# A change to a kernel

A Trainium2 kernel in raw Bass. Each change is traced through the code before it is run; then its result is given, and at the end why.

## The inputs

From the reference program:

~~~python
kernel_name = 'mk_conv_attn_hybrid_d2_conv_nchw128_r2_6cfd5d'
~~~

The reference program's inputs, by name, type and shape:

~~~text
x: float32 [2, 64, 32, 32]
L0_conv_Wq: float32 [64, 64]
L0_conv_bq: float32 [64]
L0_conv_Wk: float32 [64, 64]
L0_conv_bk: float32 [64]
L0_conv_Wv: float32 [64, 64]
L0_conv_bv: float32 [64]
L0_conv_Wo: float32 [64, 64]
L0_conv_bo: float32 [64]
L0_conv_gn_w: float32 [64]
L0_conv_gn_b: float32 [64]
L1_attn_v_matrix: float32 [4, 8, 1, 64, 64]
L1_attn_q_matrix: float32 [4, 8, 1, 64, 64]
L1_ffn_router_w: float32 [64, 8]
L1_ffn_router_b: float32 [8]
L1_ffn_expert_w: float32 [8, 64, 64]
L1_ffn_expert_b: float32 [8, 64]
~~~

## The kernel

This version passes the check below. Parts that the changes do not touch are left out, as marked.

~~~python
from contextlib import ExitStack
from concourse import mybir
ALU = mybir.AluOpType
ACT = mybir.ActivationFunctionType
AX_X = mybir.AxisListType.X
AX_XY = mybir.AxisListType.XY
AX_XYZ = mybir.AxisListType.XYZ
F32 = mybir.dt.float32
F32R = mybir.dt.float32r
BF16 = mybir.dt.bfloat16
U32 = mybir.dt.uint32
P = 128
B = 2
C = 64
N = 1024
H = 8
DH = C // H
NH = 512
HALVES = N // NH
TT = N // P
QB = 256
QT = QB // P
PP = H // 2
BLOCKS = [(b, pp, qh) for b in range(B) for pp in range(PP) for qh in range(HALVES)]
UNITS = TT * len(BLOCKS)
HT = NH // P
VW = 32
LAYERS = 4
NHEAD = 8
E = 8
SCALE = float(DH) ** -0.5
EPS = 1e-5
PARTS = 3
HG = 4
MAX_ROW = 96
SPLIT = 2
OPERAND_LOADS = 10
COMBOS = SPLIT * SPLIT
HEAD_AT = 64
TOP_ROW = COMBOS * DH
HALF_ROWS = 64
SCORE_ROWS = TOP_ROW + SPLIT
CHUNKS = (("q", 0), ("k", 0), ("k", 1), ("q", 1))
BY_POOL_CHUNK = 3
WARM_COLS = 256
SMALL_BANK = 3
FIRST_IDLE = 30
TOGETHER = 2
RUNS = UNITS // TOGETHER
RUNS_OF = TT // TOGETHER
PAIRS_OF = 2 * TOGETHER
PHASE = 3
VALUES_LAG = 4
MAX_BANKS = 4
ROWS_AHEAD = 3
LEAD = TT + 2
CATCH_UP = (0, 1)
V_TILES = {2: (0, 1), 5: (1, 3), 6: (3, 5), 7: (5, 7), 8: (7, 8)}
FILL = 8
DIRECT = 2
NORM_LAG = 3
NORM_GROUPS = ((0, 5), (5, 10), (10, 13))
TOKEN_RING = 10
NORM_AFTER = 5
LAST = len(BLOCKS) - 1
LATE = LAST - 2
ATTN_T_BANKS = (6, 0, 4)
ST_BANKS = (4, 5, 6)
WIDE_BANKS = (0, 4, 2)
WIDE_SMALL = 6
PV_BANK = 7
P_RING = 8
IN_REST = 10
IN_GATES = 12
PROJ_BANKS = (1, 3, 2)
CEN_BANKS = (0, 2, 4, 5)
QUARTER = N // P // 4
LN1_ORDER = (2, 3, 0, 1)
PIECES = ((0, 4), (4, 6), (6, 8))
YT_BANKS = (6, 7, 0, 1)
GT_BANKS = (2, 5)
GB_BANKS = (3, 4, 0, 1, 5, 2)
MOE_BANKS = (6, 7)
OUT_PIECES = ((0, NH), (NH, NH + QB), (NH + QB, N))
MOE = [(c, b, k) for c in range(2) for k in range(E // 2) for b in range(B)]
BY_POOL = [i for i in range(B, len(MOE) - B) if i % 3 == 2]
BY_DVE = [i for i in range(len(MOE)) if i not in BY_POOL]
SCALED = 6
def conv_attn_hybrid_kernel(nc, x, wqk, sel, wv, wo, cols, bv_row, vt, q_pairs, router, expw, expb, rb_row, consts, cbf, ones, out):
    with ExitStack() as ctx:
        def sb(name, shape, dt=F32):
            return ctx.enter_context(nc.sbuf_tensor(name, shape, dt))
        def sem(name):
            return ctx.enter_context(nc.semaphore(name))
        parts_dram = nc.dram_tensor("parts_scratch", (B, SPLIT, P, N), F32, kind="Internal").ap()
        psum = ctx.enter_context(nc.psum_tensor("psum", [P, 8, 512], F32))
# ... lines 97 to 111 left out
        expw_sb = sb("expw_sb", [P, E // 2, C])
# ... lines 113 to 120 left out
        select = cbf_sb[:, 1:, :]
# ... lines 122 to 143 left out
        yt2 = spare_q[:, 2 * N:4 * N].rearrange("p (b n) -> p b n", b=B)
        res = spare_q[:, 4 * N:5 * N]
        scaled = spare_q[:, 5 * N:5 * N + SCALED * NH].rearrange("p (i n) -> p i n", n=NH)
        spare = probs[:].rearrange("p u j n -> p (u j n)").rearrange("p (a n) -> p a n", n=N)
        t1, z_t, t2 = (spare[:, i, :] for i in range(1, 4))
# ... lines 149 to 182 left out
        gate_t = sb("gate_t", [P, N], BF16)
# ... lines 184 to 194 left out
        S = {n: sem(n) for n in names}
# ... lines 196 to 198 left out
        def max_jobs(g):
            start = LEAD + TOGETHER * (g + sum(e < g for e in CATCH_UP))
            return [v for v in range(start, start + TOGETHER * (1 + (g in CATCH_UP))) if v < UNITS]
        def rep_rows(tile, w, i):
            return tile[:, w, HEAD_AT * i:HEAD_AT * i + TOP_ROW].rearrange("p (r d) -> p r d", d=DH)
        def head_weights(w, i):
            return (wqk_sb[:, 0:1, :].rearrange("p o (d v) -> p o d v", d=DH)[:, :, :, w * H + i]
                    .broadcast_to([P, COMBOS, DH]))
        def head_units(w, i):
            return (ident.rearrange("p (o d v) -> p o d v", o=1, d=DH)[:, :, :, w * H + i]
                    .broadcast_to([P, COMBOS, DH]))
        def max_of(v):
            blk, k = divmod(v, TT)
            return blk, k // 2, 1 - k % 2
        def scores_of(g):
            a, b = TOGETHER * g, TOGETHER * g + 1
            return [(a, 0), (b, 0), (a, 1), (b, 1)] if max_jobs(g) else [(a, 0), (a, 1), (b, 0), (b, 1)]
        def ends_phase(p):
            return p % PHASE == PHASE - 1
        def phase_end_from(p):
            return p + (PHASE - 1 - p) % PHASE
        FIRST_WIDE = min(g for g in range(RUNS) if not max_jobs(g))
        WIDE_PAIR = PAIRS_OF * FIRST_WIDE
# ... lines 222 to 230 left out
        def rows_pair(blk):
            return phase_end_from(PAIRS_OF * (RUNS_OF * blk - ROWS_AHEAD) + PAIRS_OF - 1)
        def output_pair(blk):
            return block_done[blk] + 2 * PHASE
        def small_jobs(p):
            jobs = []
            if p == phase_end_from(PAIRS_OF * (RUNS_OF - 1) - 1):
                jobs.append(("max_r", 1, 0))
            jobs += [("out_t", blk, 0) for blk in block_done if blk < LATE and output_pair(blk) == p]
            jobs += [("max_t", blk, 0) for blk in range(DIRECT, LAST) if rows_pair(blk) == p]
            return jobs
        ST_JOBS = [("max_r", 0, 0)]
# ... lines 243 to 254 left out
        def st_banks(q):
            kind, n, _ = ST_JOBS[q]
            if kind == "unit":
                bank = WIDE_BANKS[(n - first_wide) % len(WIDE_BANKS)]
                return (bank, bank + 1)
            return (ST_BANKS[q % len(ST_BANKS)],)
        def st_before(q):
            return max((p for p in range(q) if set(st_banks(p)) & set(st_banks(q))), default=-1)
        copies_behind = {}
        for blk in range(LATE):
            g, i = divmod(block_done[blk], PAIRS_OF)
            copies_behind[st_index["scores", *scores_of(g)[i]]] = blk
        def divided_at(blk):
            return [(first, end) for first, end in NORM_GROUPS if end - 1 + NORM_LAG == blk]
        def exp_of(u, h):
            return st_index["unit", u, 0] if u >= first_wide else st_index["scores", u, h]
        block = ctx.enter_context(nc.Block())
        @block.sync
        def _(sp):
            sp.dma_start(x_sb[:, 0:NH], x[:, 0:NH]).then_inc(S["in_x0"], 16)
            sp.dma_start(consts_sb[:, 0, :], consts[:, 0:P]).then_inc(S["in_eye"], 16)
            sp.dma_start(cols_sb[:], cols).then_inc(S["in_cols"], 16)
            sp.dma_start(x_sb[:, NH:], x[:, NH:]).then_inc(S["in_x1"], 16)
            sp.dma_start(wv_sb[:], wv).then_inc(S["in_v"], 16)
            sp.dma_start(bv_sb[:], bv_row).then_inc(S["in_bv"], 16)
            sp.dma_start(wqk_sb[:, 1, :], wqk[:, 1, :]).then_inc(S["in_wqk1"], 16)
            def ones_rows(b):
                sp.wait_ge(S["fill_ready"], 1)
                sp.wait_ge(S["padded"], 2 * (b + 1))
                slots = slice(1, PP) if b == 0 else slice(PP, B * PP)
                for i in range(2):
                    at = HEAD_AT * i + TOP_ROW
                    sp.dma_start(kop[at:at + SPLIT, slots, :].rearrange("p a (c n) -> p (a c) n", n=NH).bitcast(F32),
                                 fill[:, 0:1, :].broadcast_to([SPLIT, HALVES * (slots.stop - slots.start), NH])
                                 ).then_inc(S["in_fill"], 16)
            def store_parts(b):
                sp.wait_ge(S[f"parts{b}"], HALVES)
                for s in range(SPLIT):
                    sp.dma_start(parts_dram[b, s, :, :], part[s][:, b, :]).then_inc(parts_out[b], 16)
            def operands(slot):
                b, pp = divmod(slot, PP)
                sp.wait_ge(parts_out[b], 16 * SPLIT)
                rows = parts_dram[b].rearrange("s (d v) n -> (s d) v n", d=DH)
                for i in range(2):
                    q, k = 2 * pp + i, H + 2 * pp + i
                    for op, v, at, first, size in ((qop, q, 0, 0, 2 * DH), (kop, k, 0, 0, 2 * DH),
                                                   (qop, q, 2 * DH, 0, 2 * DH), (kop, k, 2 * DH, DH, DH),
                                                   (kop, k, 3 * DH, 0, DH)):
                        to = HEAD_AT * i + at
                        sp.dma_start(op[to:to + size, slot, :].bitcast(F32),
                                     rows[first:first + size, v, :]).then_inc(ops_in[slot], 16)
            def max_rows(i):
                b, pp, qh = BLOCKS[i]
                sp.wait_ge(S["st_done"], st_index["max_t", i, 0] + 1)
                for h in range(2):
                    at = HEAD_AT * h + TOP_ROW
                    sp.dma_start(qop[at:at + SPLIT, b * PP + pp, qh * NH:(qh + 1) * NH].bitcast(F32),
                                 max_row[h * SPLIT * HT:(h + 1) * SPLIT * HT, i % 2, :]).then_inc(mrow_in[i % 2], 16)
# ... lines 313 to 350 left out
            for n, (first, end) in enumerate(OUT_PIECES):
                sp.wait_ge(S["out_done"], n + 1)
                sp.dma_start(out[:, first:end], res[:, first:end]).then_inc(S["out_written"], 16)
            sp.wait_ge(S["out_written"], 16 * len(OUT_PIECES))
        @block.tensor
        def _(pe):
# ... lines 357 to 360 left out
            def rep_constants():
                pe.wait_ge(S["eye_rep_ready"], 2)
                pe.wait_ge(S["k_units_ready"], 2)
                pe.wait_ge(S["in_cols"], 16)
                for w in range(2):
                    last = nc.tensor.matmul(psum[:, SMALL_BANK, w:w + 1], eye_rep[:, w, :], cols_sb[:, 0:1],
                                            start=True, stop=True, skip_group_check=True)
                last.then_inc(S["small_full"], 1)
# ... lines 369 to 377 left out
            def queries_and_keys(b, hf, bank):
                return nc.tensor.matmul(psum[:, bank, :], wqk_sb[:, b, :], x_sb[:, hf * NH:(hf + 1) * NH],
                                        start=True, stop=True)
            def half_queries_and_keys(hf, c):
                return nc.tensor.matmul(psum[:, 4 + hf, c * QB:(c + 1) * QB], wqk_sb[:, 0, :],
                                        x_sb[:, hf * NH + c * QB:hf * NH + (c + 1) * QB], start=True, stop=True,
                                        skip_group_check=True)
            def v_tiles(first, end):
                for t in range(first, end):
                    last = nc.tensor.matmul(psum[:, 6 + t // 4, (t % 4) * P:(t % 4 + 1) * P], x_sb[:, t * P:(t + 1) * P],
                                            wv_sb[:], start=True, stop=True, skip_group_check=True)
                    if t % 4 == 3:
                        last.then_inc(S["v_full"], 1)
# ... lines 391 to 412 left out
            def st_free(job):
                q = st_index[job]
                if st_before(q) >= 0:
                    pe.wait_ge(S["st_done"], st_before(q) + 1)
                return st_banks(q)[0]
# ... lines 418 to 445 left out
            def rows_of_max(blk, bank):
                pe.wait_ge(S["max_split"], blk + 1)
                for t in range(HT):
                    last = nc.tensor.matmul(psum[:, bank, t * P:(t + 1) * P], max_wide[:, t, :], ident_r[:],
                                            start=True, stop=True, skip_group_check=True)
                return last
            def first_rows(blk):
                rows_of_max(blk, st_free(("max_r", blk, 0))).then_inc(S["st_full"], 1)
            def fill(bank, at, start):
                for _ in range(FILL):
                    nc.tensor.matmul(psum[:, bank, at:at + P], idle[:, 0:P], idle[:],
                                     start=start, stop=True, skip_group_check=True)
            def maxima_to_rows(blk):
                pe.wait_ge(S["max_split"], blk + 1)
                bank = st_free(("max_t", blk, 0))
                nc.tensor.transpose(psum[0:SPLIT * 2 * HT, bank, 0:P], max_part[:, blk % 2, :, :, :].rearrange("p h s t -> p (h s t)"),
                                    ident).then_inc(S["st_full"], 1)
            def output_to_tokens(blk, bank):
                pe.wait_ge(S["o_copied"], blk + 1)
                for q in range(QT):
                    last = nc.tensor.transpose(psum[:, bank, q * P:(q + 1) * P],
                                               o_sb[:, blk % 2, q * P:(q + 1) * P], ident)
                return last
            def attn_to_channels(i):
                if i == 0:
                    pe.wait_ge(S["slot_free"], HALVES * UNITS)
                    pe.wait_ge(S["normed"], LATE)
                    pe.wait_ge(S["late_normed"], LAST - LATE)
                else:
                    pe.wait_ge(S["last_normed"], 1)
                for q, tile in enumerate(range(*PIECES[i])):
                    last = nc.tensor.transpose(psum[:, ATTN_T_BANKS[i], q * P:(q + 1) * P], attn[:, tile, :, :], ident)
                last.then_inc(S["attn_t_full"], 1)
# ... lines 479 to 499 left out
            def values_until(n):
                while half_units[0] < n:
                    u, first = divmod(half_units[0], 2)
                    end = 2 if first or half_units[0] + 2 <= n else 1
                    values(u, first, end)
                    half_units[0] += end - first
            def small_work(p):
                for kind, blk, _ in small_jobs(p):
                    if kind == "max_r":
                        first_rows(blk)
                    elif kind == "max_t":
                        maxima_to_rows(blk)
                    else:
                        output_to_tokens(blk, st_free((kind, blk, 0))).then_inc(S["st_full"], 1)
            def after_pair(p):
                if p in values_goal:
                    values_until(values_goal[p])
                small_work(p)
            def keep_warm(n, bank):
                for _ in range(n):
                    nc.tensor.matmul(psum[:, bank, 0:WARM_COLS], ident_bf, cbf_sb[:, 1:1 + WARM_COLS // P, :],
                                     start=True, stop=True, skip_group_check=True)
# ... lines 522 to 534 left out
            for v in range(LEAD):
# ... lines 536 to 544 left out
                elif v == 6:
                    pe.wait_ge(S["rep_act"], len(CHUNKS) + 1)
                if v in V_TILES:
                    v_tiles(*V_TILES[v])
# ... lines 549 to 583 left out
            def units(first, end):
                for u in range(first, end):
                    for h in range(2):
                        scores(u, h)
            def late_output(blk):
                if blk == LATE:
                    pe.wait_ge(S["late_row_in"], 2)
                else:
                    pe.wait_ge(S["late_normed"], blk - LATE)
                output_to_tokens(blk, WIDE_SMALL).then_inc(S["late_t_full"], 1)
# ... lines 594 to 624 left out
            def column(bank, left, right, start, stop):
                return nc.tensor.matmul(psum[:, bank, 0:1], left, right, start=start, stop=stop, skip_group_check=True)
            def subtract_mean(i):
                first, end = PIECES[i]
                n = (end - first) * P
                nc.tensor.matmul(psum[:, PROJ_BANKS[i], 0:n], ident, neg_mean[:].broadcast_to([P, n]),
                                 start=False, stop=True, skip_group_check=True).then_inc(S["centred"], 1)
            pe.wait_ge(S["off_avg_ready"], 1)
            for bank in (4, 0):
                column(bank, off_avg, cols_sb[:, 1:2], True, False)
            keep_warm(2, PV_BANK)
            pe.wait_ge(S["mean_ready"], 1)
            column(4, off_avg, mv[:, 0:1], False, True).then_inc(S["off_full"], 1)
            column(0, neg_avg, mv[:, 0:1], False, True).then_inc(S["mean_full"], 1)
            column(5, avg, mv[:, 1:2], True, False)
            pe.wait_ge(S["off_sq_ready"], 1)
            column(5, avg, off_sq[:], False, True).then_inc(S["var_full"], 1)
            pe.wait_ge(S["neg_mean_ready"], 1)
            for i in (1, 2, 0):
# ... lines 644 to 652 left out
            def image(b):
                return slice(b * C, (b + 1) * C)
# ... lines 655 to 660 left out
            def tokens_to_channels(c):
                for t in range(4 * c, 4 * c + 4):
                    last = nc.tensor.transpose(psum[:, PROJ_BANKS[c], (t % 4) * P:(t % 4 + 1) * P], z[:, t, :], ident)
                last.then_inc(S["zt_full"], 1)
            def by_image(bank, left, right):
                for b in range(B):
                    last = nc.tensor.matmul(psum[image(b), bank, 0:C], left[image(b), :], right[image(b), :],
                                            start=True, stop=True, skip_group_check=True)
                return last
            for l in range(LAYERS):
# ... lines 671 to 688 left out
                if l < LAYERS - 1:
                    by_image(6, gram, w_l).then_inc(S["u_full"], 1)
                    by_image(7, w_l, tt_l if l else eye2_sb).then_inc(S["tt_full"], 1)
                    pe.wait_ge(S["u_ready"], l + 1)
                    by_image(5, w_l, u_l).then_inc(S["gram_full"], 1)
# ... lines 694 to 705 left out
            for i in range(4):
                pe.wait_ge(S["t2_ready"], i // 2 + 1 if i < 3 else 3)
                for t in range(QUARTER * i, QUARTER * (i + 1)):
                    last = nc.tensor.matmul(cen2[:, t, 0:P + B * E], t2[:, t * P:(t + 1) * P], cen_rw[:],
# ... lines 710 to 716 left out
                for b in range(B):
                    for t in range(4 * c, 4 * c + 4):
                        last = nc.tensor.transpose(psum[:, YT_BANKS[2 * c + b], (t % 4) * P:(t % 4 + 1) * P],
                                                   y[:, t, b, :, :], ident)
                    last.then_inc(S["yt_full"], 1)
            keep_warm(3, GB_BANKS[0])
            pe.wait_ge(S["logits_read"], 1)
            for c in range(2):
                pe.wait_ge(S["gate_split"], c + 1)
                for t in range(TT // 2):
                    last = nc.tensor.transpose(psum[:, GT_BANKS[c], t * P // 2:(t + 1) * P // 2].bitcast(BF16),
                                               gate_part[:, c * TT // 2 + t, :], ident_bf)
                last.then_inc(S["gt_full"], 1)
            pe.wait_ge(S["gt0_ready"], 1)
            pe.wait_ge(S["expb_split"], 1)
            def gate_bank_free(i):
                if i < len(GB_BANKS) and GB_BANKS[i] in YT_BANKS:
                    pe.wait_ge(S["yt_ready"], YT_BANKS.index(GB_BANKS[i]) + 1)
                if i < len(GB_BANKS) and GB_BANKS[i] == GT_BANKS[1]:
                    pe.wait_ge(S["gt1_ready"], 1)
                if i == len(MOE) // 2:
                    pe.wait_ge(S["gt1_ready"], 1)
                r = i - len(GB_BANKS)
                if r in BY_DVE:
                    pe.wait_ge(S["scaled_dve"], BY_DVE.index(r) + 1)
                elif r >= 0:
                    pe.wait_ge(S["gb_copied"], BY_POOL.index(r) + 1)
            def gates_over_rows(i):
                c, b, k = MOE[i]
                rows = slice(b * HALF_ROWS, (b + 1) * HALF_ROWS)
                nc.tensor.matmul(psum[:, GB_BANKS[i % len(GB_BANKS)], :], select[rows, k, :],
                                 gate_t[rows, c * NH:(c + 1) * NH], start=True, stop=True).then_inc(S["gb_full"], 1)
            def expert_bias(c):
                for s in range(3):
                    nc.tensor.matmul(psum[:, MOE_BANKS[c], :], expb_part[:, s, :],
                                     gate_t[:, c * NH:(c + 1) * NH], start=s == 0, stop=False,
                                     skip_group_check=True)
            def experts(first):
                pair = range(first, first + B)
                for r in pair:
                    if r in BY_DVE:
                        pe.wait_ge(S["scaled_dve"], BY_DVE.index(r) + 1)
                    else:
                        pe.wait_ge(S["scaled_pool"], BY_POOL.index(r) + 1)
                for r in pair:
                    c, b, k = MOE[r]
                    nc.tensor.matmul(psum[b * C:(b + 1) * C, MOE_BANKS[c], :], expw_sb[:, k, :],
                                     scaled[:, r % SCALED, :], start=False, stop=k == E // 2 - 1,
                                     skip_group_check=True).then_inc(S["moe_done"], 1)
            def broadcasts(first, end):
                for i in range(first, end):
                    gate_bank_free(i)
                for i in range(first, end):
                    gates_over_rows(i)
            broadcasts(0, 4)
            expert_bias(0)
            broadcasts(4, SCALED)
            for first in range(0, len(MOE), B):
                if first == len(MOE) // 2:
                    expert_bias(1)
                experts(first)
                broadcasts(first + SCALED, min(first + SCALED + B, len(MOE)))
        @block.gpsimd
        def _(pool):
            nc.gpsimd.memset(eye_rep[:], 0.0).then_inc(S["pool_chain"], 1)
            pool.wait_ge(S["pool_chain"], 1)
            nc.gpsimd.memset(v_aug[:, 0:TT // 2, :, :, :], 0.0).then_inc(S["pool_chain"], 1)
            pool.wait_ge(S["in_eye"], 16)
            for i in range(2):
                nc.gpsimd.tensor_copy(rep_rows(eye_rep, 0, i), head_units(0, i)).then_inc(S["eye_rep_ready"], 1)
            nc.gpsimd.tensor_copy(ident_r[:], ident).then_inc(S["ident_r_ready"], 1)
            nc.gpsimd.memset(max_wide[:].bitcast(U32), 0).then_inc(S["ident_r_ready"], 1)
            nc.gpsimd.memset(v_aug[:, TT // 2:, :, :, :], 0.0).then_inc(S["pool_chain"], 1)
            pool.wait_ge(S["pool_chain"], 3)
# ... lines 791 to 793 left out
            def pad(b):
                slots = slice(1, PP) if b == 0 else slice(PP, B * PP)
                for n, op in enumerate((qop, kop)):
                    nc.gpsimd.memset(op[:, slots, :].bitcast(U32), 0).then_inc(S["padded"], 1)
                    pool.wait_ge(S["padded"], 2 * b + n + 1)
            pad(0)
            for hf in range(HALVES):
                at = slice(hf * NH, (hf + 1) * NH)
                pool.wait_ge(S["parts0_in"], 2 * (hf + 1))
                nc.gpsimd.tensor_tensor(part[1][:, 0, at].bitcast(F32R), rest[:, 0, at], part[0][:, 0, at],
                                        ALU.subtract).then_inc(S["parts0"], 1)
            pool.wait_ge(S["rep_act"], len(CHUNKS) + 1)
            nc.gpsimd.tensor_tensor(qop[:, 0, NH:], rep_q1[:], rep_part[:, BY_POOL_CHUNK, :], ALU.add).then_inc(S["rep_pool"], 1)
            chain = [3]
            def link(ins):
                chain[0] += 1
                ins.then_inc(S["pool_chain"], 1)
                pool.wait_ge(S["pool_chain"], chain[0])
            split_done = {}
            def split(first, parts, rest_, last_inc):
                link(nc.gpsimd.tensor_copy(parts[0], first))
                link(nc.gpsimd.tensor_tensor(rest_, first, parts[0], ALU.subtract))
                link(nc.gpsimd.tensor_copy(parts[1], rest_))
                nc.gpsimd.tensor_tensor(parts[2], rest_, parts[1], ALU.subtract).then_inc(S[last_inc], 1)
                split_done[last_inc] = split_done.get(last_inc, 0) + 1
                pool.wait_ge(S[last_inc], split_done[last_inc])
            def normalize(blk):
                b, pp, qh = BLOCKS[blk]
                pool.wait_ge(S["rden_ready"], blk + 1)
                dst = attn[:, qh * HT:(qh + 1) * HT, b, pp * 2 * DH:(pp + 1) * 2 * DH]
                nc.gpsimd.tensor_tensor(dst.rearrange("p t (h d) -> p t h d", h=2),
                                        o_tok[:, blk % TOKEN_RING, :, 0:DH].rearrange("p (t h) d -> p t h d", h=2),
                                        rden[:, blk % TOKEN_RING, :, :].rearrange("p t (h o) -> p t h o", o=1)
                                        .broadcast_to([P, HT, 2, DH]), ALU.mult).then_inc(S["normed"], 1)
            for blk in range(len(BLOCKS)):
                for first, end in divided_at(blk):
# ... lines 830 to 833 left out
                if blk < DIRECT or blk == LAST:
                    if blk:
                        pool.wait_ge(S["st_full"], st_index["max_r", min(blk, DIRECT) - 1, 0] + 1)
                    value = negmax[:, i, :].rearrange("p (h t o) -> p h t o", h=2, o=1)
                    wide = max_wide[:].rearrange("p t (h a) -> p h t a", h=2)
# ... lines 839 to 850 left out
                if blk == 0:
# ... lines 852 to 854 left out
                    nc.gpsimd.tensor_tensor(v_at, v_at,
                                            bv_sb[:].rearrange("p (o h d) -> p o h d", o=1, d=DH).broadcast_to([P, TT, B * H, DH]),
                                            ALU.add).then_inc(S["v_ready"], 1)
                    pool.wait_ge(S["v_ready"], 1)
                if blk == DIRECT:
                    nc.gpsimd.memset(select.bitcast(U32), 0).then_inc(S["halves_zero"], 1)
                    nc.gpsimd.memset(expb_sb[:], 0.0).then_inc(S["halves_zero"], 1)
                    nc.gpsimd.memset(gate_part[:].bitcast(U32), 0).then_inc(S["gate_zeroed"], 1)
# ... lines 863 to 872 left out
                if blk == 11:
                    pool.wait_ge(S["in_eye"], 16)
                    pool.wait_ge(S["in_rest"], 16 * IN_REST)
                    nc.gpsimd.tensor_tensor(off_avg, ident, neg_avg, ALU.add).then_inc(S["off_avg_ready"], 1)
                    pool.wait_ge(S["in_gates"], 16 * IN_GATES)
                    split(expb_sb[:], [expb_part[:, s, :] for s in range(3)], expb_rest[:], "expb_split")
            for n, i in enumerate(BY_POOL):
                c, b, k = MOE[i]
                pool.wait_ge(S["gb_copied"], n + 1)
                if i >= SCALED:
                    pool.wait_ge(S["moe_done"], i - SCALED + 1)
                if n == 0:
                    pool.wait_ge(S["yt_ready"], 4)
                nc.gpsimd.tensor_tensor(scaled[:, i % SCALED, :], gate_copy[:, n % 2, :],
                                        yt2[:, b, c * NH:(c + 1) * NH], ALU.mult).then_inc(S["scaled_pool"], 1)
                pool.wait_ge(S["scaled_pool"], n + 1)
        @block.scalar
        def _(act):
# ... lines 891 to 897 left out
            def first_part(i, first, end):
                what, hf = CHUNKS[i]
                w = int(what == "k")
                nc.scalar.activation(rep_part[:, i, first:end].bitcast(F32R), psum[:, 4 + i, first:end], ACT.Identity,
                                     bias=rep_cols[:, 4 + w:5 + w], scale=rep_cols[:, 2 + w:3 + w]).then_inc(S["rep_act"], 1)
# ... lines 903 to 927 left out
            def copy_output(blk):
                act.wait_ge(S["pv_done"], TT * (blk + 1))
                if blk == LAST:
                    act.wait_ge(S["late_t_full"], 1)
                elif blk >= 2:
                    act.wait_ge(S["st_full"], st_index["out_t", blk - 2, 0] + 1)
                nc.scalar.activation(o_sb[:, blk % 2, :], psum[:, PV_BANK, 0:QB], ACT.Copy).then_inc(S["o_copied"], 1)
            for q, (kind, n, h) in enumerate(ST_JOBS):
                act.wait_ge(S["st_full"], q + 1)
# ... lines 937 to 977 left out
            def roots(i, n):
                act.wait_ge(S["var_ready"], i)
                nc.scalar.activation(root[:, 0:n], ssq[:, 0:n], ACT.Abs_reciprocal_sqrt, bias=eps_col[:], scale=1.0 / C).then_inc(S["root_ready"], 1)
# ... lines 981 to 1010 left out
                if t == TT - 3:
                    act.wait_ge(S["delta_ready"], 1)
                    nc.scalar.activation(ed[:], dlt[:], ACT.Exp).then_inc(S["exp2_ready"], 1)
                for b in range(B):
                    nc.scalar.activation(y[:, t, b, :, :],
                                         cen2[:, t:t + 1, b * C:(b + 1) * C].broadcast_to([P, 2, C]), ACT.Copy,
                                         scale=rstd[:, t * B + b:t * B + b + 1]).then_inc(S["y_ready"], 1)
            for i in range(4):
                c, b = divmod(i, 2)
                act.wait_ge(S["yt_full"], i + 1)
                nc.scalar.activation(yt2[:, b, c * NH:(c + 1) * NH], psum[:, YT_BANKS[i], :],
                                     ACT.Copy).then_inc(S["yt_ready"], 1)
            act.wait_ge(S["gt_full"], 2)
            nc.scalar.activation(gate_t[:, NH:], psum[:, GT_BANKS[1], 0:NH // 2].bitcast(BF16),
                                 ACT.Copy).then_inc(S["gt1_ready"], 1)
            for n, i in enumerate(BY_POOL):
                act.wait_ge(S["gb_full"], i + 1)
                if n >= 2:
                    act.wait_ge(S["scaled_pool"], n - 1)
                nc.scalar.activation(gate_copy[:, n % 2, :], psum[:, GB_BANKS[i % len(GB_BANKS)], :],
                                     ACT.Copy).then_inc(S["gb_copied"], 1)
        @block.vector
        def _(dve):
            V = nc.vector
            chain = [0]
            def link(ins):
                chain[0] += 1
                ins.then_inc(S["dve_chain"], 1)
                dve.wait_ge(S["dve_chain"], chain[0])
# ... lines 1040 to 1060 left out
            dve.wait_ge(S["tops_zero"], 1)
            V.tensor_reduce(tops[:, 1:2], by_head[:, :, TOP_ROW:SCORE_ROWS], AX_XY, ALU.add).then_inc(S["marks_ready"], 1)
            dve.wait_ge(S["marks_ready"], 3)
            dve.wait_ge(S["small_full"], 1)
            V.tensor_tensor(rep_cols[:, 4:5], psum[:, SMALL_BANK, 0:1], rep_cols[:, 2:3], ALU.mult).then_inc(S["rep_cols_ready"], 1)
            V.scalar_tensor_tensor(out=rep_cols[:, 5:6], in0=psum[:, SMALL_BANK, 1:2], scalar=tops[:, 1:2],
                                   in1=rep_cols[:, 3:4], op0=ALU.add, op1=ALU.mult).then_inc(S["rep_cols_ready"], 1)
            V.tensor_tensor(rep_cols[:, 0:2], psum[:, SMALL_BANK, 0:2], tops[:], ALU.add).then_inc(S["rep_cols_ready"], 1)
            dve.wait_ge(S["rep_full"], 1)
            dve.wait_ge(S["rep_cols_ready"], 1)
            V.tensor_scalar(rep_part[:, 0, 0:QB].bitcast(F32R), psum[:, 4, 0:QB], rep_cols[:, 2:3], rep_cols[:, 4:5],
                            ALU.mult, ALU.add).then_inc(S["rep_part_ready"], 1)
            dve.wait_ge(S["rep_cols_ready"], 3)
            dve.wait_ge(S["rep_part_ready"], 1)
            def second_part(i, first, end):
                what, hf = CHUNKS[i]
                w = int(what == "k")
                V.scalar_tensor_tensor(out=(kop if w else qop)[:, 0, hf * NH + first:hf * NH + end],
                                       in0=psum[:, 4 + i, first:end], scalar=rep_cols[:, w:w + 1],
                                       in1=rep_part[:, i, first:end], op0=ALU.add, op1=ALU.add).then_inc(S["rep_dve"], 1)
            second_part(0, 0, QB)
            dve.wait_ge(S["rep_act"], 1)
# ... lines 1083 to 1087 left out
            def denominators(blk):
                for first, end in divided_at(blk):
                    dve.wait_ge(S["st_done"], st_index["out_t", end - 1, 0] + 1)
                    at = slice(first % TOKEN_RING, first % TOKEN_RING + end - first)
                    if end > TOKEN_RING:
                        dve.wait_ge(S["normed"], end - TOKEN_RING)
                    V.reciprocal(rden[:, at, :, :].rearrange("p k t h -> p k (t h)"),
                                 o_tok[:, at, :, DH]).then_inc(S["rden_ready"], end - first)
            def both_halves(blk):
                i = blk % 2
                dve.wait_ge(S["slot_free"], HALVES * TT * (blk + 1))
                if blk >= 2:
                    dve.wait_ge(S["max_split"], blk - 1)
                V.tensor_tensor(negmax[:, i, :], half_max[:, i, 0, :], half_max[:, i, 1, :], ALU.min).then_inc(S["maxima_done"], 1)
            for v in range(UNITS):
                blk, t, h = max_of(v)
# ... lines 1104 to 1116 left out
            def late_copy(blk):
                dve.wait_ge(S["pv_done"], TT * (blk + 1))
                dve.wait_ge(S["st_full"], st_index["out_t", blk - 2, 0] + 1)
                V.tensor_copy(o_sb[:, blk % 2, :], psum[:, PV_BANK, 0:QB]).then_inc(S["o_copied"], 1)
            def divided(blk, bank):
                b, pp, qh = BLOCKS[blk]
                o = psum[:, bank, 0:QT * P].rearrange("p (t h v) -> p t h v", t=HT, h=2)
                link(V.reciprocal(rden[:, blk % TOKEN_RING, :, :], o[:, :, :, DH]))
                return V.tensor_tensor(attn[:, qh * HT:(qh + 1) * HT, b, pp * 2 * DH:(pp + 1) * 2 * DH]
                                       .rearrange("p t (h d) -> p t h d", h=2), o[:, :, :, 0:DH],
                                       rden[:, blk % TOKEN_RING, :, :].rearrange("p t (h o) -> p t h o", o=1)
                                       .broadcast_to([P, HT, 2, DH]), ALU.mult)
            def late_normalize(blk):
                dve.wait_ge(S["late_t_full"], blk - LATE + 1)
                dve.wait_ge(S["normed"], blk + 1 - TOKEN_RING)
                divided(blk, WIDE_SMALL).then_inc(S["late_normed"], 1)
# ... lines 1133 to 1140 left out
            late_copy(LATE + 1)
            dve.wait_ge(S["rep_full"], len(CHUNKS))
            dve.wait_ge(S["qk_full"], HALVES)
            dve.wait_ge(S["v_full"], 2)
            dve.wait_ge(S["st_full"], st_index["qk", 1, 0] + 1)
            V.tensor_scalar(x_sb[:], x_sb[:], cols_sb[:, 3:4], None, ALU.add).then_inc(S["x_shifted"], 1)
            late_normalize(LATE + 1)
            def copy_channels(i):
                first, end = PIECES[i]
                dve.wait_ge(S["attn_t_full"], i + 1)
                V.tensor_copy(attn_t[:, first * P:end * P],
                              psum[:, ATTN_T_BANKS[i], 0:(end - first) * P]).then_inc(S["attn_t_copied"], 1)
            def statistics(i):
                first, end = PIECES[i]
                dve.wait_ge(S["proj_full"], i + 1)
                for n in range(first // QT, end // QT):
                    at = n * QB - first * P
                    last = V.bn_stats(bn[:, n, :], psum[:, PROJ_BANKS[i], at:at + QB])
                return last
# ... lines 1160 to 1170 left out
            def reciprocal_roots(norm):
                link(V.tensor_scalar(var_eps[:], ssq[:], -0.5 / C, -0.5 * EPS, ALU.mult, ALU.add))
                dve.wait_ge(S["root_ready"], norm + 1)
                link(V.tensor_tensor(newton[:], root[:], root[:], ALU.mult))
                link(V.tensor_tensor(newton[:], newton[:], var_eps[:], ALU.mult))
                return V.scalar_tensor_tensor(out=rstd[:], in0=newton[:], scalar=1.5, in1=root[:], op0=ALU.add, op1=ALU.mult)
            y0, w, h = root[:, 0:1], newton[:, 0:1], newton[:, 1:2]
            dve.wait_ge(S["root_ready"], 1)
            V.scalar_tensor_tensor(out=w, in0=y0, scalar=-0.5, in1=y0, op0=ALU.mult, op1=ALU.mult).then_inc(S["dve_chain"], 1)
            V.tensor_tensor(h, y0, cols_sb[:, 2:3], ALU.mult).then_inc(S["dve_chain"], 1)
            chain[0] += 2
            dve.wait_ge(S["dve_chain"], chain[0] - 1)
# ... lines 1183 to 1185 left out
            for i in LN1_ORDER:
# ... lines 1187 to 1189 left out
                V.scalar_tensor_tensor(out=t1[:, at], in0=psum[:, PROJ_BANKS[piece], at.start - PIECES[piece][0] * P:at.stop - PIECES[piece][0] * P],
                                       scalar=gain[:], in1=x_sb[:, at], op0=ALU.mult, op1=ALU.add).then_inc(S["t1_ready"], 1)
            def token_rstd(norm):
                for n, i in enumerate(LN1_ORDER if norm == 1 else range(4)):
                    dve.wait_ge(S[f"sq{norm}_ready"], n + 1)
                    last = V.tensor_reduce(ssq[:, 4 * i:4 * i + 4],
                                           sq[:, QUARTER * i:QUARTER * (i + 1), :].rearrange("p t (b c) -> p (t b) c", b=B),
                                           AX_X, ALU.add)
                last.then_inc(S["var_ready"], 1)
                dve.wait_ge(S["var_ready"], norm)
                return reciprocal_roots(norm)
            link(token_rstd(1))
            for i in range(4):
                V.tensor_tensor(z[:, QUARTER * i:QUARTER * (i + 1), :].rearrange("p t (b c) -> p t b c", b=B),
                                psum[:, CEN_BANKS[i], 0:QUARTER * P].rearrange("p (t b c) -> p t b c", b=B, c=C),
                                rstd[:, 4 * i:4 * i + 4].rearrange("p (t b o) -> p t b o", b=B, o=1)
                                .broadcast_to([P, QUARTER, B, C]), ALU.mult).then_inc(S["z_ready"], 1)
            dve.wait_ge(S["gram0_full"], 1)
            V.tensor_copy(gram[:], psum[:, 6, 0:C]).then_inc(S["gram_ready"], 1)
            for l in range(LAYERS):
# ... lines 1210 to 1213 left out
                dve.wait_ge(S["m_full"], l + 1)
                V.tensor_scalar(w_l[:], psum[:, 4, 0:C], 1.0 / (N * NHEAD), None, ALU.mult).then_inc(S["w_ready"], 1)
                if l < LAYERS - 1:
                    dve.wait_ge(S["u_full"], l + 1)
# ... lines 1218 to 1220 left out
            for first, size in ((0, NH), (NH, QB), (NH + QB, QB)):
                dve.wait_ge(S["attn2_full"], first // NH + 1)
                V.tensor_tensor(t2[:, first:first + size], psum[:, first // NH, first % NH:first % NH + size],
                                t1[:, first:first + size], ALU.add).then_inc(S["t2_ready"], 1)
            token_rstd(2).then_inc(S["rstd_ready"], 1)
            dve.wait_ge(S["rstd_ready"], 1)
            G8 = TT * B // 2
            def halves(step):
                for c in range(2):
                    dve.wait_ge(S["dve_chain"], chain[0] - 1)
                    chain[0] += 1
                    step(c).then_inc(S["dve_chain"], 1)
            def of(v, c):
                return v[:, c * G8:(c + 1) * G8]
            def over_e(v, c):
                return of(v, c).rearrange("p (a o) -> p a o", o=1).broadcast_to([P, G8, E])
            def over_tokens(v):
                return v[:].rearrange("p (o e) -> p o e", o=1).broadcast_to([P, G8, E])
            dve.wait_ge(S["in_rest"], 16 * IN_REST)
            V.tensor_tensor(lg[:].rearrange("p (t b) e -> p t b e", b=B),
                            cen2[:, :, P:P + B * E].rearrange("p t (b e) -> p t b e", b=B),
                            rstd[:].rearrange("p (t b o) -> p t b o", b=B, o=1).broadcast_to([P, TT, B, E]),
                            ALU.mult).then_inc(S["logits_read"], 1)
            dve.wait_ge(S["logits_read"], 1)
            halves(lambda c: V.tensor_tensor(of(lg, c), of(lg, c), over_tokens(rb_sb), ALU.add))
            def largest_of(logits, largest):
                halves(lambda c: V.tensor_reduce(of(largest, c), of(logits, c), AX_X, ALU.max))
            def weigh_places(logits, largest):
                halves(lambda c: V.tensor_tensor(of(cand, c), of(logits, c), over_e(largest, c), ALU.is_equal))
                halves(lambda c: V.tensor_tensor(of(cand, c), of(cand, c), over_tokens(weight_sb), ALU.mult))
                halves(lambda c: V.tensor_reduce(of(pick, c), of(cand, c), AX_X, ALU.max))
            def one_hot(hot):
                halves(lambda c: V.tensor_tensor(of(hot, c), over_tokens(weight_sb), over_e(pick, c), ALU.is_equal))
# ... lines 1254 to 1262 left out
            dve.wait_ge(S["exp2_ready"], 1)
            V.tensor_scalar(gate1[:], ed[:], 1.0, None, ALU.add).then_inc(S["share_ready"], 1)
            one_hot(hot2)
            dve.wait_ge(S["share_ready"], 1)
# ... lines 1267 to 1270 left out
            halves(lambda c: V.tensor_tensor(of(gates, c), of(gates, c), over_e(gate1, c), ALU.mult))
            dve.wait_ge(S["gate_zeroed"], 1)
            def by_tile(v, c):
                return of(v, c).rearrange("p (t b) e -> p t b e", b=B)
            def gp(s, c):
                return gate_part[:, c * TT // 2:(c + 1) * TT // 2, :].rearrange("p t (b r) -> p t b r", b=B)[:, :, :, s * E:(s + 1) * E]
            halves(lambda c: V.tensor_copy(gp(0, c), by_tile(gates, c)))
            halves(lambda c: V.tensor_tensor(by_tile(gate_rest, c), by_tile(gates, c), gp(0, c), ALU.subtract))
            halves(lambda c: V.tensor_copy(gp(1, c), by_tile(gate_rest, c)))
            for c in range(2):
                dve.wait_ge(S["dve_chain"], chain[0] - 1 + c)
                V.tensor_tensor(gp(2, c), by_tile(gate_rest, c), gp(1, c), ALU.subtract).then_inc(S["gate_split"], 1)
            dve.wait_ge(S["gt_full"], 1)
            V.tensor_copy(gate_t[:, 0:NH], psum[:, GT_BANKS[0], 0:NH // 2].bitcast(BF16)).then_inc(S["gt0_ready"], 1)
            for n, i in enumerate(BY_DVE):
                c, b, k = MOE[i]
                dve.wait_ge(S["gb_full"], i + 1)
                dve.wait_ge(S["yt_ready"], 2 * c + b + 1)
                if i >= SCALED:
                    dve.wait_ge(S["moe_done"], i - SCALED + 1)
                V.tensor_tensor(scaled[:, i % SCALED, :], psum[:, GB_BANKS[i % len(GB_BANKS)], :],
                                yt2[:, b, c * NH:(c + 1) * NH], ALU.mult).then_inc(S["scaled_dve"], 1)
                if i == BY_DVE[-3]:
                    dve.wait_ge(S["moe_done"], len(MOE) // 2)
                    V.tensor_tensor(res[:, 0:NH], psum[:, MOE_BANKS[0], :], t2[:, 0:NH], ALU.add).then_inc(S["out_done"], 1)
            dve.wait_ge(S["moe_done"], len(MOE))
            for first, end in OUT_PIECES[1:]:
                V.tensor_tensor(res[:, first:end], psum[:, MOE_BANKS[1], first - NH:end - NH], t2[:, first:end],
                                ALU.add).then_inc(S["out_done"], 1)
def kernel(**inputs):
    import numpy as np
    import concourse.bacc as bacc
    from concourse.bass_utils import run_bass_kernel_spmd
    f32 = np.float32
    get = {k.removeprefix("L0_conv_").removeprefix("L1_"): np.asarray(v, f32) for k, v in inputs.items()}
    def diag(a, n=B):
        out = np.zeros((n * a.shape[0], n * a.shape[1]), a.dtype)
        for i in range(n):
            out[i * a.shape[0]:(i + 1) * a.shape[0], i * a.shape[1]:(i + 1) * a.shape[1]] = a
        return out
    x = get["x"].reshape(P, N)
    def by_channel(q, k):
        return np.stack([q, k]).reshape(2, H, DH, -1).transpose(2, 0, 1, 3).reshape(P, -1)
# ... lines 1314 to 1317 left out
    cols = np.stack([by_channel(get["bq"], get["bk"])[:, 0]] + [np.tile(get[n], B) for n in ("bo", "gn_w", "gn_b")], 1)
    bv_row = np.broadcast_to(np.tile(get["bv"], B), (P, P))
    v, q = get["attn_v_matrix"][:, :, 0], get["attn_q_matrix"][:, :, 0]
    by_parity = v.reshape(LAYERS, NHEAD // 2, 2, C, C)
    vt = np.tile(by_parity.transpose(4, 0, 2, 1, 3).reshape(C, LAYERS, 2, NHEAD // 2 * C), (B, 1, 1, 1))
# ... lines 1323 to 1326 left out
    expb[:3 * B * E] = np.tile(diag(get["ffn_expert_b"]), (3, 1))
# ... lines 1328 to 1332 left out
    consts = np.concatenate([eye, centre, -avg, avg, diag(np.ones((C, C), f32)), eye * (N * NHEAD),
                             np.broadcast_to(np.arange(E, 0, -1, dtype=f32), (P, E)), np.tile(np.eye(C, dtype=f32), (B, 1))], 1)
    select = np.zeros((P, B * E // 2, P), f32)
# ... lines 1336 to 1352 left out
    for name, a in dict(x=x, wqk=wqk, sel=take.astype(bf), wv=diag(get["Wv"].T.copy()), wo=diag(get["Wo"].T.copy()), cols=cols, bv_row=bv_row, vt=vt,
# ... lines 1354 to 1357 left out
        args.append(nc.dram_tensor(f"in_{name}", a.shape, mybir.dt.from_np(a.dtype), kind="ExternalInput").ap())
    args.append(nc.dram_tensor("out", (P, N), F32, kind="ExternalOutput").ap())
# ... lines 1360 to 1363 left out
~~~

## The check

Each version is built for the chip and then run in the instruction-level simulator with its race detector on. The run must end, and the outputs must be finite and agree with the reference within bounds. A version can fail by a data race, a semaphore race, a deadlock, NaN or inf, wrong values, a read of memory that it has not written, or a refusal by the build. The simulator fills memory that was never written with NaN and refuses most reads of bytes that still belong to an earlier tile.

## Change 1, to the kernel above

~~~diff
--- before.py
+++ after.py
@@ -264,6 +264,8 @@
         for blk in range(LATE):
             g, i = divmod(block_done[blk], PAIRS_OF)
             copies_behind[st_index["scores", *scores_of(g)[i]]] = blk
+        def scaled_by_dve(i):
+            return BY_DVE.index(i) + 1 + B
         def divided_at(blk):
             return [(first, end) for first, end in NORM_GROUPS if end - 1 + NORM_LAG == blk]
         def exp_of(u, h):
@@ -726,8 +728,8 @@
                 for t in range(TT // 2):
                     last = nc.tensor.transpose(psum[:, GT_BANKS[c], t * P // 2:(t + 1) * P // 2].bitcast(BF16),
                                                gate_part[:, c * TT // 2 + t, :], ident_bf)
-                last.then_inc(S["gt_full"], 1)
-            pe.wait_ge(S["gt0_ready"], 1)
+                    if t == 1 and c == 0 or t == TT // 2 - 1:
+                        last.then_inc(S["gt_full"], 1)
             pe.wait_ge(S["expb_split"], 1)
             def gate_bank_free(i):
                 if i < len(GB_BANKS) and GB_BANKS[i] in YT_BANKS:
@@ -738,44 +740,60 @@
                     pe.wait_ge(S["gt1_ready"], 1)
                 r = i - len(GB_BANKS)
                 if r in BY_DVE:
-                    pe.wait_ge(S["scaled_dve"], BY_DVE.index(r) + 1)
+                    pe.wait_ge(S["scaled_dve"], scaled_by_dve(r))
                 elif r >= 0:
                     pe.wait_ge(S["gb_copied"], BY_POOL.index(r) + 1)
-            def gates_over_rows(i):
+            def gates_over_rows(i, first, end):
                 c, b, k = MOE[i]
                 rows = slice(b * HALF_ROWS, (b + 1) * HALF_ROWS)
-                nc.tensor.matmul(psum[:, GB_BANKS[i % len(GB_BANKS)], :], select[rows, k, :],
-                                 gate_t[rows, c * NH:(c + 1) * NH], start=True, stop=True).then_inc(S["gb_full"], 1)
+                nc.tensor.matmul(psum[:, GB_BANKS[i % len(GB_BANKS)], first:end], select[rows, k, :],
+                                 gate_t[rows, c * NH + first:c * NH + end], start=True, stop=True,
+                                 skip_group_check=True).then_inc(S["gb_full"], 1)
             def expert_bias(c):
                 for s in range(3):
                     nc.tensor.matmul(psum[:, MOE_BANKS[c], :], expb_part[:, s, :],
                                      gate_t[:, c * NH:(c + 1) * NH], start=s == 0, stop=False,
                                      skip_group_check=True)
-            def experts(first):
-                pair = range(first, first + B)
-                for r in pair:
-                    if r in BY_DVE:
-                        pe.wait_ge(S["scaled_dve"], BY_DVE.index(r) + 1)
-                    else:
-                        pe.wait_ge(S["scaled_pool"], BY_POOL.index(r) + 1)
-                for r in pair:
-                    c, b, k = MOE[r]
-                    nc.tensor.matmul(psum[b * C:(b + 1) * C, MOE_BANKS[c], :], expw_sb[:, k, :],
-                                     scaled[:, r % SCALED, :], start=False, stop=k == E // 2 - 1,
-                                     skip_group_check=True).then_inc(S["moe_done"], 1)
+            def experts_of(r, first, end):
+                c, b, k = MOE[r]
+                return nc.tensor.matmul(psum[b * C:(b + 1) * C, MOE_BANKS[c], first:end], expw_sb[:, k, :],
+                                        scaled[:, r % SCALED, first:end], start=False, stop=k == E // 2 - 1,
+                                        skip_group_check=True)
+            def first_experts():
+                for half in range(2):
+                    pe.wait_ge(S["scaled_dve"], B * (half + 1))
+                    for r in range(B):
+                        last = experts_of(r, half * QB, (half + 1) * QB)
+                        if half:
+                            last.then_inc(S["moe_done"], 1)
+            def experts(first, end):
+                for pair in range(first, end, B):
+                    for r in range(pair, pair + B):
+                        if r in BY_DVE:
+                            pe.wait_ge(S["scaled_dve"], scaled_by_dve(r))
+                        else:
+                            pe.wait_ge(S["scaled_pool"], BY_POOL.index(r) + 1)
+                    for r in range(pair, pair + B):
+                        experts_of(r, 0, NH).then_inc(S["moe_done"], 1)
             def broadcasts(first, end):
-                for i in range(first, end):
-                    gate_bank_free(i)
-                for i in range(first, end):
-                    gates_over_rows(i)
-            broadcasts(0, 4)
+                for pair in range(first, end, B):
+                    for i in range(pair, pair + B):
+                        gate_bank_free(i)
+                    for i in range(pair, pair + B):
+                        gates_over_rows(i, 0, NH)
+            for half in range(2):
+                pe.wait_ge(S["gt0_ready"], half + 1)
+                for i in range(B):
+                    gates_over_rows(i, half * QB, (half + 1) * QB)
+            broadcasts(2, 4)
             expert_bias(0)
-            broadcasts(4, SCALED)
-            for first in range(0, len(MOE), B):
-                if first == len(MOE) // 2:
-                    expert_bias(1)
-                experts(first)
-                broadcasts(first + SCALED, min(first + SCALED + B, len(MOE)))
+            broadcasts(4, 6)
+            expert_bias(1)
+            first_experts()
+            broadcasts(6, 12)
+            experts(2, 8)
+            broadcasts(12, 16)
+            experts(8, 16)
         @block.gpsimd
         def _(pool):
             nc.gpsimd.memset(eye_rep[:], 0.0).then_inc(S["pool_chain"], 1)
@@ -1020,11 +1038,11 @@
                 act.wait_ge(S["yt_full"], i + 1)
                 nc.scalar.activation(yt2[:, b, c * NH:(c + 1) * NH], psum[:, YT_BANKS[i], :],
                                      ACT.Copy).then_inc(S["yt_ready"], 1)
-            act.wait_ge(S["gt_full"], 2)
+            act.wait_ge(S["gt_full"], 3)
             nc.scalar.activation(gate_t[:, NH:], psum[:, GT_BANKS[1], 0:NH // 2].bitcast(BF16),
                                  ACT.Copy).then_inc(S["gt1_ready"], 1)
             for n, i in enumerate(BY_POOL):
-                act.wait_ge(S["gb_full"], i + 1)
+                act.wait_ge(S["gb_full"], i + 1 + B)
                 if n >= 2:
                     act.wait_ge(S["scaled_pool"], n - 1)
                 nc.scalar.activation(gate_copy[:, n % 2, :], psum[:, GB_BANKS[i % len(GB_BANKS)], :],
@@ -1280,19 +1298,28 @@
             for c in range(2):
                 dve.wait_ge(S["dve_chain"], chain[0] - 1 + c)
                 V.tensor_tensor(gp(2, c), by_tile(gate_rest, c), gp(1, c), ALU.subtract).then_inc(S["gate_split"], 1)
-            dve.wait_ge(S["gt_full"], 1)
-            V.tensor_copy(gate_t[:, 0:NH], psum[:, GT_BANKS[0], 0:NH // 2].bitcast(BF16)).then_inc(S["gt0_ready"], 1)
-            for n, i in enumerate(BY_DVE):
+            for half in range(2):
+                dve.wait_ge(S["gt_full"], half + 1)
+                V.tensor_copy(gate_t[:, half * QB:(half + 1) * QB],
+                              psum[:, GT_BANKS[0], half * QB // 2:(half + 1) * QB // 2].bitcast(BF16)).then_inc(S["gt0_ready"], 1)
+            def gated(i, first, end):
                 c, b, k = MOE[i]
-                dve.wait_ge(S["gb_full"], i + 1)
+                V.tensor_tensor(scaled[:, i % SCALED, first:end], psum[:, GB_BANKS[i % len(GB_BANKS)], first:end],
+                                yt2[:, b, c * NH + first:c * NH + end], ALU.mult).then_inc(S["scaled_dve"], 1)
+            for half in range(2):
+                for i in range(B):
+                    dve.wait_ge(S["gb_full"], B * half + i + 1)
+                    dve.wait_ge(S["yt_ready"], i + 1)
+                    gated(i, half * QB, (half + 1) * QB)
+            for i in BY_DVE[B:]:
+                c, b, k = MOE[i]
+                dve.wait_ge(S["gb_full"], i + 1 + B)
                 dve.wait_ge(S["yt_ready"], 2 * c + b + 1)
                 if i >= SCALED:
                     dve.wait_ge(S["moe_done"], i - SCALED + 1)
-                V.tensor_tensor(scaled[:, i % SCALED, :], psum[:, GB_BANKS[i % len(GB_BANKS)], :],
-                                yt2[:, b, c * NH:(c + 1) * NH], ALU.mult).then_inc(S["scaled_dve"], 1)
-                if i == BY_DVE[-3]:
-                    dve.wait_ge(S["moe_done"], len(MOE) // 2)
-                    V.tensor_tensor(res[:, 0:NH], psum[:, MOE_BANKS[0], :], t2[:, 0:NH], ALU.add).then_inc(S["out_done"], 1)
+                gated(i, 0, NH)
+            dve.wait_ge(S["moe_done"], len(MOE) // 2)
+            V.tensor_tensor(res[:, 0:NH], psum[:, MOE_BANKS[0], :], t2[:, 0:NH], ALU.add).then_inc(S["out_done"], 1)
             dve.wait_ge(S["moe_done"], len(MOE))
             for first, end in OUT_PIECES[1:]:
                 V.tensor_tensor(res[:, first:end], psum[:, MOE_BANKS[1], first - NH:end - NH], t2[:, first:end],
~~~

### Trace

1. The hunks in order.
 - A helper `scaled_by_dve(i)` is added, returning `BY_DVE.index(i) + 1 + B`.
 - PE gate transposes: `gt_full` now rises after c=0,t=1, after c=0,t=3 and after c=1,t=3. The single `gt0_ready` wait is removed from this place. Banks 2 and 5.
 - PE broadcasts, biases and experts: MOE items 0 and 1 are done in two column halves (banks 3 and 4, `scaled` slots 0 and 1). The order of the rest is changed. `gb_full`, `scaled_dve`, `moe_done`.
 - ACT: `gt_full` wait 2 becomes 3, and the `gb_full` wait gains B.
 - DVE: `gate_t` is copied in two halves from bank 2, items 0 and 1 are gated in halves, the other `gb_full` waits are offset by B, and the first output add moves behind the loop.

2. The tables. `MOE` has i = 8c + 2k + b, 16 entries. `BY_POOL` is 2, 5, 8, 11, and `BY_DVE` is 0, 1, 3, 4, 6, 7, 9, 10, 12, 13, 14, 15. `GB_BANKS` gives items 0..5 banks 3, 4, 0, 1, 5, 2. Item 6 returns to bank 3.

3. Do the counts of `gb_full` match? PE raises it to 1 and 2 for the first halves of items 0 and 1, and to 3 and 4 for the second halves. Item i >= 2 then makes it i + 3. DVE waits `B * half + i + 1` = 1, 2, 3, 4, then `i + 1 + B`, which is 6 for item 3 and 18 for item 15. ACT waits 5 for item 2 and 14 for item 11. All match, and one engine does all the increments in order.

4. Does `scaled_dve` match? Half 0 gives 1 and 2, half 1 gives 3 and 4, item 3 gives 5, item 15 gives 14. `scaled_by_dve(0)` is 3, (1) is 4, (3) is 5 and (15) is 14. `first_experts` waits 2 and then 4, which covers both items of each half. Correct.

5. Can PE stall for ever?
 - `broadcasts(2, 4)` needs `yt_ready` 3 and 4, produced by ACT before its `gt_full` wait.
 - `broadcasts(4, 6)` needs `gt1_ready`, which ACT sets after `gt_full` 3, raised earlier on PE.
 - `broadcasts(6, 12)` needs `scaled_dve` 3, 4, 5, 6 and `gb_copied` 1 and 2. DVE items 3 and 4 need `gb_full` 6 and 7, already raised. ACT's copies for items 2 and 5 need 5 and 8, also raised.
 - `experts(2, 8)` needs DVE items 6 and 7, whose `moe_done` waits of 1 and 2 are met by `first_experts`.
 - `broadcasts(12, 16)` needs items 6 and 7, `gb_copied` 3 (`scaled_pool` 1, `gb_full` 11) and item 9 (`moe_done` 4). All precede it.
 - `experts(8, 16)` needs, for item 14, `moe_done` 9, which expert 8 gives, and for item 15, `moe_done` 10.
 No cycle appears.

6. Are bank reuses by the biases covered? `expert_bias(0)` writes bank 6, formerly YT; `broadcasts(2, 4)` has waited `yt_ready` 4. It reads `gate_t[:, 0:NH]` after `gt0_ready` 2. `expert_bias(1)` writes bank 7 under the same wait and reads the second half of `gate_t` after `gt1_ready` 1. Item 5 overwrites bank 2, whose two DVE reads are behind `gt0_ready` 2. The removed single wait is replaced by these.

7. Is accumulation intact? The bias's first matmul has `start=s == 0` over a whole bank, and the experts use `start=False`. The half-width expert matmuls add where bits are set. Splitting items 0 and 1 leaves each column with the same set of sums. In banks 3 and 4, the second half's `start=True` clears bits, not data, so the first half's numbers remain. Values hold if timing does.

8. Does the early `gt_full` let two engines into bank 2? PE runs four transposes for c=0 into `psum[:, GT_BANKS[0], ...]`: fp32 columns 0:64, 64:128, 128:192, 192:256. The increment now fires at t=1. DVE runs `dve.wait_ge(S["gt_full"], half + 1)` with half=0 and reads `psum[:, 2, 0:128]`. Transposes t=2 and t=3 follow on PE with no wait on DVE between them. The columns are disjoint and the bytes themselves are safe, but bank and all four quadrants are the same. The Trainium skill's PSUM page says that a TensorE write and a VectorE access of the same bank and quadrant collide even at disjoint columns, and that guarding must go by bank × quadrant. Previously the increment came after the last transpose of the bank, so the pair was ordered. Now nothing orders it.

9. Is there a second such place? After copying both halves, DVE runs `gated(0, 0, QB)`, reading bank 3 columns 0:256 once `gb_full` is 1. PE's half 1 waits only `gt0_ready` 2, which DVE raised before that read, and then writes bank 3 columns 256:512. No line holds this write for the DVE read. Item 1 has the same form in bank 4: DVE reads 0:256 after `gb_full` 2, and PE's second write waits for nothing from it. So the new half-width scheme has unordered same-bank pairs in banks 2, 3 and 4.

10. Could the printed code show that such sharing is tolerated? DVE reads `psum[:, 4, 0:QB]` of chunk 0 and ACT's `first_part` may read the other columns, but ACT's calls and waits are left out. For a PE write beside a read, the printed stages use separate banks: `PROJ_BANKS` and `ATTN_T_BANKS` give each piece its own bank, though pieces 1 and 2 would fit in one. This does not excuse the new pairs; how finely the detector treats a bank remains the uncertainty.

11. The late output add: `res[:, 0:NH]` waits `moe_done` 8 and reads bank 6, whose last writer is item 7's expert. PE then writes only bank 7 and the broadcast banks. `out_done` still rises in order 1, 2, 3. This closes.

12. Operand legality: the half copy starts at fp32 column 128 of bank 2, viewed as 256 bf16 values, which fits `gate_t[:, 256:512]`. The PSUM writes are fp32 or paired bf16 transposes, each run even and word aligned. Nothing here is refused.

13. Weighing: counts, slots, progress and sums all hold. The fault met first is PE's transposes t=2,3 into bank 2 beside DVE's read of its first half, followed by the second-half broadcasts into banks 3 and 4. The forecast is a PSUM bank conflict reported as a data race, with some doubt left for a detector that compares only bytes.

Verdict before the run: it fails with a data race (chance of passing: 35 in 100).

### Result

The version failed with a data race.

~~~text
PsumBankConflict: PSUM bank conflict (core 0): DVE READ(psum) and the earlier PE WRITE(psum) both use PSUM bank 2, partitions 0-31, and nothing orders them: the earlier instruction is PE instruction #1544 and engine DVE is only synchronized with PE instructions through #1542.
Prior Instruction I-2644 :  PE Matmult out=[dt.bfloat16@psum_set+2432:[[8192, 128], [1, 128]]] in=[dt.bfloat16@cbf_sb_set:[[640, 128], [1, 128]], dt.bfloat16@gate_part_set+384:[[1024, 128], [1, 128]]] start_tensor_calc=True stop_tensor_calc=True is_transpose=True tile_size=(128, 128) tile_position=(0, 0)  update:S[gt_full]++1
Current Instruction I-4701 : DVE TensorCopy wait:S[gt_full]>=1 out=[dt.bfloat16@gate_t_set:[[1024, 128], [1, 256]]] in=[dt.bfloat16@psum_set+2048:[[8192, 128], [1, 256]]]  update:S[gt0_ready]++1
~~~

## Trying a fix

Step 8 found this fault: DVE's TensorCopy, released by `gt_full` 1, reads bank 2 while PE #1544, at `psum_set+2432`, writes tile t=3; DVE is synchronized only through #1542. Step 9 names the same slip in banks 3 and 4. Each later PE write must wait for DVE's earlier read.

~~~diff
--- before.py
+++ after.py
@@ -727,4 +727,6 @@
                 pe.wait_ge(S["gate_split"], c + 1)
                 for t in range(TT // 2):
+                    if c == 0 and t == 2:
+                        pe.wait_ge(S["gt0_ready"], 1)
                     last = nc.tensor.transpose(psum[:, GT_BANKS[c], t * P // 2:(t + 1) * P // 2].bitcast(BF16),
                                                gate_part[:, c * TT // 2 + t, :], ident_bf)
@@ -785,4 +787,6 @@
                 pe.wait_ge(S["gt0_ready"], half + 1)
                 for i in range(B):
+                    if half:
+                        pe.wait_ge(S["scaled_dve"], i + 1)
                     gates_over_rows(i, half * QB, (half + 1) * QB)
             broadcasts(2, 4)
~~~

DVE's first copy now precedes transposes t=2,3, and each first-half gating precedes the second write to its bank. No cycle forms: that copy needs only `gt_full` 1, and the two gatings need `gt_full` 2, `gb_full` 1 and 2 and `yt_ready` 1 and 2, none behind the new waits. No increment is added, so every count stays. Left-out lines and a hidden fault in the reordered expert stage remain the risk; passing is likely. Chance of passing: 87 in 100.

The patched version passed the check.

The check passed, and the patch cures the fault by real order; the patched version was not run on a chip. The banks 3 and 4 waits were not tested alone. Given up: transposes t=2 and t=3, and what follows them on PE, beside DVE's first copy, and each second-half broadcast, and what follows it on PE, beside the first gating of its own bank. The forecast's "none behind the new waits" is false: `gt_full` 2 and `gb_full` 1 and 2 follow the `gt0_ready` wait on PE. No cycle forms, because that wait needs only `gt_full` 1, and PE raises `gt_full` 2 and `gb_full` 1 and 2 before it reaches the `scaled_dve` waits.

## Why change 1 failed

The Trainium skill's PSUM page decides it: engines are kept apart by bank and quadrant, not by address. Before the change, `gt_full` rose after bank 2's last transpose, and each broadcast filled its whole bank before `gb_full` rose.

A chip could be harmed too (not run): that page measured `PSUM_COLLISION` for such overlaps, disjoint columns included, with mostly wrong data read. Whether they overlap depends on timing.

The trace in hindsight. Step 8 decided it, and its reading of the code holds. The recounts agree: `gb_full` ends at 18, `scaled_dve` at 14, item 14 needs `moe_done` 9. The failing run settles the doubt in steps 10 and 13 about a detector that compares only bytes: it goes by bank and partitions.

Step 9's pairs in banks 3 and 4 are unordered by the same rule, but no run reported them. The patched version keeps both halves in those banks and holds each second write for `scaled_dve` 1 or 2, so PE can fill one bank while DVE reads the other. Step 10 rested partly on left-out ACT calls and waits.

To carry over. When a reader on another engine can start on part of a PSUM bank, check whether the producing engine still writes that bank and quadrant afterwards without waiting for the read; disjoint columns do not make the pair safe.
